# A change to a kernel

A Trainium2 kernel in Tile. Each change is traced through the code before it is run; then its result is given, and at the end why.

## The inputs

From the reference program:

~~~python
kernel_name = 'mk_decoder_preln_d1_seqx_r4_23ee3c'
~~~

The reference program's inputs, by name, type and shape:

~~~text
x: float32 [4, 512, 512]
ctx_512: float32 [4, 512, 128]
L0_attn_weight_qkv: float32 [3072, 512]
L0_attn_weight_proj: float32 [512, 2048]
L0_ffn_gate_w: float32 [8, 512]
L0_ffn_w1: float32 [8, 352, 512]
L0_ffn_w2: float32 [8, 352, 512]
L0_ffn_w3: float32 [8, 512, 352]
L0_ffn_sw1: float32 [704, 512]
L0_ffn_sw2: float32 [704, 512]
L0_ffn_sw3: float32 [512, 704]
~~~

## The kernel

This version passes the check below. Parts that the changes do not touch are left out, as marked.

~~~python
from contextlib import ExitStack
import concourse.bass as bass
import concourse.tile as tile
from concourse import mybir
from concourse.masks import make_causal_mask, make_identity
from concourse._compat import with_exitstack
F32 = mybir.dt.float32
BF16 = mybir.dt.bfloat16
AF = mybir.ActivationFunctionType
ALU = mybir.AluOpType
AX = mybir.AxisListType
PSUM = bass.MemoryType.PSUM
P = 128
B, S, HID = 4, 512, 512
NT = S // P
NC = HID // P
NKV, QPG, D = 4, 4, 128
XKV, XG, XD = 8, 4, 16
E, I = 8, 352
IS = 2 * I
NI = -(-IS // P)
TT = B * NT
NTILE = (2 * B * S + E * (P - 1)) // P
I32 = mybir.dt.int32
IC = [(0, 128), (128, 128), (256, 96)]
EPS = 1e-5
MASK = -3.0e38
@with_exitstack
def decoder_kernel(
# ... lines 30 to 32 left out
    cx: bass.AP,
    wqkvT: bass.AP,
    wprojT: bass.AP,
    gateT: bass.AP,
# ... lines 37 to 41 left out
    sw3T: bass.AP,
    out: bass.AP,
):
    nc = tc.nc
    const = ctx.enter_context(tc.tile_pool(name="const", bufs=1))
    xpool = ctx.enter_context(tc.tile_pool(name="xpool", bufs=1))
    small = ctx.enter_context(tc.tile_pool(name="small", bufs=4))
    ident = const.tile([P, P], F32, tag="ident", name="ident")
    make_identity(nc, ident)
    ident16 = const.tile([P, P], BF16, tag="ident16", name="ident16")
    nc.vector.tensor_copy(ident16, ident)
# ... lines 53 to 57 left out
    nc.gpsimd.memset(ones16, 1.0)
    tri16 = const.tile([P, P], BF16, tag="tri16", name="tri16")
    nc.gpsimd.affine_select(
        out=tri16,
        in_=ones16,
        compare_op=ALU.is_gt,
        fill=0.0,
        base=0,
        pattern=[[1, P]],
        channel_multiplier=-1,
    )
    column = const.tile([P, P], F32, tag="column", name="column")
    nc.gpsimd.iota(
        column,
        pattern=[[1, P]],
        base=0,
        channel_multiplier=0,
        allow_small_or_imprecise_dtypes=True,
    )
    back = const.tile([P, TT], F32, tag="back", name="back")
    nc.gpsimd.iota(
        back,
        pattern=[[1, TT]],
        base=-TT,
        channel_multiplier=0,
        allow_small_or_imprecise_dtypes=True,
    )
    rownum = const.tile([P, 1], F32, tag="rownum", name="rownum")
    nc.gpsimd.iota(
        rownum,
        pattern=[[0, 1]],
        base=0,
        channel_multiplier=1,
        allow_small_or_imprecise_dtypes=True,
    )
    mults = const.tile([P, E, TT], F32, tag="mults", name="mults")
    nc.gpsimd.iota(
        mults,
        pattern=[[0, E], [P, TT]],
        base=0,
        channel_multiplier=0,
        allow_small_or_imprecise_dtypes=True,
    )
    tileno = const.tile([P, NTILE, E], F32, tag="tileno", name="tileno")
    nc.gpsimd.iota(
        tileno,
        pattern=[[1, NTILE], [0, E]],
        base=0,
        channel_multiplier=0,
        allow_small_or_imprecise_dtypes=True,
    )
    mhalf = const.tile([P, NT], F32, tag="mhalf", name="mhalf")
    nc.gpsimd.memset(mhalf, -0.5)
    before = const.tile([P, E, E], F32, tag="before", name="before")
    nc.gpsimd.memset(before, 1.0)
    nc.gpsimd.affine_select(
        out=before,
        in_=before,
        compare_op=ALU.is_gt,
        fill=0.0,
        base=0,
        pattern=[[1, E], [-1, E]],
# ... lines 120 to 143 stand in the diff
            nc.tensor.transpose(t[:, c, :], src[:, c * P : (c + 1) * P], ident)
        copy(dst[:, :, s * P : (s + 1) * P], t)
    QSCALE = float(1.0 / D**0.5)
    OFF = [0, 128, 384, 768]
    late_pj = ctx.enter_context(ExitStack())
    pj = late_pj.enter_context(tc.tile_pool(name="proj", bufs=1, side="right"))
    with ExitStack() as ph:
        wp = ph.enter_context(tc.tile_pool(name="wattn", bufs=1))
        p2 = ph.enter_context(tc.tile_pool(name="a2", bufs=2))
        ps = ph.enter_context(tc.tile_pool(name="aps", bufs=2, space=PSUM))
        nc.sync.dma_start(xb[0], x[0].rearrange("(s p) d -> p s d", p=P))
        wqkv_v = wqkvT.rearrange("(c p) (g w) -> p c g w", p=P, g=NKV)
        wv = wp.tile([P, NC, NKV, D], F32, tag="wv", name="wv")
        for c in range(NC):
            nc.sync.dma_start(wv[:, c], wqkv_v[:, c, :, (QPG + 1) * D :])
        wqk, wpr = [], []
        for g in range(NKV):
            t = wp.tile([P, NC, (QPG + 1) * D], F32, tag=f"wqk{g}", name=f"wqk{g}")
            nc.sync.dma_start(t, wqkv_v[:, :, g, : (QPG + 1) * D])
            wqk.append(t)
            t = pj.tile([P, QPG, HID], F32, tag=f"wpr{g}", name=f"wpr{g}")
            nc.sync.dma_start(
                t,
                wprojT[g * QPG * D : (g + 1) * QPG * D].rearrange(
                    "(h p) d -> p h d", p=P
                ),
            )
            wpr.append(t)
            if g + 1 < B:
                nc.sync.dma_start(
                    xb[g + 1], x[g + 1].rearrange("(s p) d -> p s d", p=P)
                )
        def norm_and_v(b):
            xnT = p2.tile([P, NC, S], F32, tag="xnT", name=f"xnT{b}", bufs=1)
            xn = [
                p2.tile([P, HID], F32, tag="xn", name=f"xn{b}_{s}", bufs=4)
                for s in range(NT)
            ]
            layernorm(b, lambda s: xn[s])
            for s in range(NT):
                transpose_in(ps, xn[s], xnT, s, nc.scalar.copy)
            v = []
            for s in range(NT):
                pv = ps.tile([P, HID], F32, tag="mm", name=f"pv{b}_{s}")
                for c in range(NC):
                    nc.tensor.matmul(
                        pv,
                        lhsT=xnT[:, c, s * P : (s + 1) * P],
                        rhs=wv[:, c].rearrange("p g d -> p (g d)"),
                        start=c == 0,
                        stop=c == NC - 1,
                    )
                vt = p2.tile([P, NKV, D], F32, tag="v", name=f"v{b}_{s}", bufs=5)
                nc.scalar.copy(vt.rearrange("p g d -> p (g d)"), pv)
                v.append(vt)
            return xnT, v
        def project(b, g, h, xnT):
            pq = ps.tile([P, S], F32, tag="mm", name=f"pq{b}_{g}_{h}")
            for c in range(NC):
                nc.tensor.matmul(
                    pq,
                    lhsT=wqk[g][:, c, h * D : (h + 1) * D],
                    rhs=xnT[:, c, :],
                    start=c == 0,
                    stop=c == NC - 1,
                )
            if h == QPG:
                t = p2.tile([P, S], F32, tag="kT", name=f"kT{b}_{g}")
                nc.scalar.copy(t, pq)
            else:
                t = p2.tile([P, S], F32, tag="qT", name=f"qT{b}_{g}_{h}", bufs=3)
                nc.scalar.mul(t, pq, QSCALE)
            return t
        def softmax_rows(b, g, h, qT, kT):
            pr = p2.tile([P, 10 * P], F32, tag="pr", name=f"pr{b}_{g}_{h}")
            nmx = small.tile([P, NT], F32, tag="nmx", name=f"nmx{b}_{g}_{h}")
            sm = small.tile([P, NT], F32, tag="sm", name=f"sm{b}_{g}_{h}")
            for i in range(NT):
                n = (i + 1) * P
                sc = ps.tile([P, S], F32, tag="sc", name=f"sc{b}_{g}_{h}_{i}")
# ... lines 224 to 233 left out
                nc.vector.tensor_reduce(
                    nmx[:, i : i + 1], sc[:, :n], AX.X, ALU.max, negate=True
                )
                nc.scalar.activation(
                    pr[:, OFF[i] : OFF[i] + n],
                    sc[:, :n],
                    AF.Exp,
# ... lines 241 to 243 left out
            rs = small.tile([P, NT], F32, tag="rs", name=f"rs{b}_{g}_{h}")
            nc.vector.reciprocal(rs, sm)
            for i in range(NT):
                q = pr[:, OFF[i] : OFF[i] + (i + 1) * P]
                nc.vector.tensor_scalar(q, q, rs[:, i : i + 1], None, ALU.mult)
            return pr
        def attend(b, g, h, pr, v):
            prT = p2.tile([P, NT, S], F32, tag="prT", name=f"prT{b}_{g}_{h}", bufs=1)
            for i in range(NT):
                t = ps.tile([P, NC, P], F32, tag="t", name=f"tp{b}_{g}_{h}_{i}")
                for j in range(i + 1):
                    nc.tensor.transpose(
                        t[:, j, :], pr[:, OFF[i] + j * P : OFF[i] + (j + 1) * P], ident
                    )
                copy = nc.scalar.copy if i == 1 else nc.vector.tensor_copy
                copy(prT[:, : i + 1, i * P : (i + 1) * P], t[:, : i + 1, :])
            po = ps.tile([P, S], F32, tag="po", name=f"po{b}_{g}_{h}")
            for j in range(NT):
                nc.tensor.matmul(
                    po[:, j * P :],
                    lhsT=v[j][:, g, :],
                    rhs=prT[:, j, j * P :],
                    start=j == 0,
                    stop=j == NT - 1,
                )
            o = pj.tile([P, S], F32, tag="oT", name=f"oT{b}_{g}_{h}", bufs=NKV * QPG)
            nc.scalar.copy(o, po)
            return o
        def add_projection(b, g, outs):
            for s in range(NT):
                pj = ps.tile([P, HID], F32, tag="mm", name=f"pj{b}_{g}_{s}")
                for h in range(QPG):
                    nc.tensor.matmul(
                        pj,
                        lhsT=outs[h][:, s * P : (s + 1) * P],
                        rhs=wpr[g][:, h, :],
                        start=h == 0,
                        stop=h == QPG - 1,
                    )
                nc.vector.tensor_tensor(xb[b][:, s, :], pj, xb[b][:, s, :], ALU.add)
        late = None
        last_outs = []
        def finish(b, g, h, pr, v, outs):
            outs.append(attend(b, g, h, pr, v))
            if h == QPG - 1:
                if b == B - 1:
                    last_outs.append(outs)
                else:
                    add_projection(b, g, outs)
        for b in range(B):
            xnT, v = norm_and_v(b)
            for g in range(NKV):
                kT = project(b, g, QPG, xnT)
                outs = []
                for h in range(QPG):
                    qT = project(b, g, h, xnT)
                    pr = softmax_rows(b, g, h, qT, kT)
                    if late is not None:
                        finish(*late)
                    late = (b, g, h, pr, v, outs)
        finish(*late)
    fpool = ctx.enter_context(tc.tile_pool(name="ffn", bufs=1))
    dram = ctx.enter_context(tc.tile_pool(name="dram", bufs=1, space=bass.MemoryType.DRAM))
    normed = dram.tile([B * S + 1, HID], F32, tag="normed", name="normed")
    probs = fpool.tile([P, TT, E], F32, tag="probs", name="probs")
# ... lines 309 to 322 stand in the diff
        nonlocal sh, sw12, swl, sw3, hT
        sh = late_sh.enter_context(tc.tile_pool(name="shared", bufs=1, side="right"))
        sw12 = sh.tile([P, NC, 2, IS - HALF], F32, tag="sw12", name="sw12")
        swl = sh.tile([P, NC, 2, HALF], F32, tag="swl", name="swl")
# ... lines 327 to 338 stand in the diff
    def group(jobs, bank, name, operands, done):
        held = []
        for k, (lhsT, rhs) in enumerate(operands):
# ... lines 342 to 348 stand in the diff
                    done(held[0])
            jobs.append(job)
# ... lines 351 to 359 stand in the diff
        fn = fnTs[b]
        for j in range(NI - 1):
# ... lines 362 to 371 stand in the diff
                    bank,
                    f"sh{b}_{j}_{k}",
                    [
                        (sw12[:, c, k, j * P : (j + 1) * P], fn[:, c, :])
                        for c in range(NC)
                    ],
                    done,
# ... lines 379 to 389 stand in the diff
            jobs,
            bank,
            f"sh{b}_l",
            [(swl[:, c].rearrange("p k i -> p (k i)"), fn[:, c, :]) for c in range(NC)],
            both,
        )
        for s in range(NT):
            cols = slice(s * P, (s + 1) * P)
            group(
                jobs,
                bank,
                f"sy{b}_{s}",
                [(hT[j][:, cols], sw3[:, j, :]) for j in range(NI - 1)]
                + [(hT[NI - 1][HALF:, cols], sw3[HALF:, NI - 1, :])],
                add_to(b, s, True),
            )
        return jobs
    with ExitStack() as ph:
        p1 = ph.enter_context(tc.tile_pool(name="c1", bufs=1))
        p2 = ph.enter_context(tc.tile_pool(name="c2", bufs=2))
        ps = ph.enter_context(tc.tile_pool(name="cps", bufs=1, space=PSUM))
        NB = 4
        NU = B * XKV
        qTs = [p1.tile([P, S], F32, tag=f"qT{n}", name=f"cqT{n}") for n in range(NB)]
        kTs = [p1.tile([P, S], F32, tag=f"kT{n}", name=f"ckT{n}") for n in range(NB)]
        vpad = [
            p1.tile([P, NT, XKV, 32], F32, tag=f"vpad{n}", name=f"vpad{n}") for n in range(2)
# ... lines 417 to 439 stand in the diff
            return t[:, n * P : (n + 1) * P]
# ... lines 441 to 478 stand in the diff
            s, gp = divmod(step, 2)
            if step == 0:
                nmxs[n] = p2.tile([P, NT, XG], F32, tag="nmx", name=f"cnmx{n}")
            scs = [single(f"s1_{n}_{step}_{i}") for i in range(2)]
# ... lines 483 to 489 stand in the diff
                        start=True,
                        stop=True,
                    )
                )
# ... lines 494 to 513 stand in the diff
            q, k = qTs[n % NB], kTs[n % NB]
            t, gp = divmod(step, 2)
            scs = [
                ps.tile([P, S], F32, tag="s2", name=f"s2_{n}_{step}_{i}", bufs=3)
                for i in range(2)
            ]
            ws = [
                p2.tile([P, S], F32, tag="w", name=f"w{n}_{step}_{i}", bufs=10)
                for i in range(2)
            ]
# ... lines 524 to 530 stand in the diff
                        start=True,
                        stop=True,
                    )
# ... lines 534 to 545 stand in the diff
                    start=t == 0,
                    stop=t == NT - 1,
# ... lines 548 to 596 stand in the diff
                        start=c == 0,
# ... lines 598 to 636 stand in the diff
                bank,
                f"pl{s}",
                [
                    (last_outs[g][h][:, s * P : (s + 1) * P], wpr[g][:, h, :])
                    for g in range(NKV)
                    for h in range(QPG)
                ],
                add_to(B - 1, s),
            )
        def run(some, count):
            for job in some[:count]:
# ... lines 648 to 663 stand in the diff
                run(fill, len(fill))
                late_pj.close()
                open_shared()
            mm1, mm2, after = [], [], []
            if 0 <= m < NU:
                ws, exps = weights(m, mstep, mm2)
                after.append(exps)
            if n < NU:
                after.append(row_maxima(n, step, mm1))
            for j in range(2):
                for mm in (mm2, mm1):
                    if mm:
# ... lines 676 to 691 stand in the diff
                last = None
            if 0 < n <= NU and step == 0:
# ... lines 694 to 704 stand in the diff
                if mstep % 2 == 0:
                    held = ws
# ... lines 707 to 728 stand in the diff
    w1all = wall.tile([P, E, NC, I], F32, tag="w1all", name="w1all")
    w2all = wall.tile([P, E, NC, I], F32, tag="w2all", name="w2all")
    slots, gains = [], []
    with ExitStack() as ph:
        ps = ph.enter_context(tc.tile_pool(name="dps", bufs=1, space=PSUM))
        pd = ph.enter_context(ExitStack())
        p2 = pd.enter_context(tc.tile_pool(name="d2", bufs=1))
        sel = p2.tile([P, TT, E], BF16, tag="sel", name="sel")
        nc.vector.tensor_scalar(sel, ranks, 1.5, None, ALU.is_lt)
        pos = ps.tile([P, TT, E], F32, tag="pos", name="pos")
        nc.tensor.matmul(pos, lhsT=tri16, rhs=sel, start=True, stop=False)
        for d in range(1, TT):
            nc.tensor.matmul(
                pos[:, d:, :],
                lhsT=ones16,
                rhs=sel[:, : TT - d, :],
                start=False,
                stop=d == TT - 1,
            )
        tot = ps.tile([P, E], F32, tag="tot", name="tot")
        for d in range(TT):
            nc.tensor.matmul(
                tot, lhsT=ones16, rhs=sel[:, d, :], start=d == 0, stop=d == TT - 1
            )
        full = p2.tile([P, E, TT], F32, tag="full", name="full")
        nc.vector.tensor_tensor(
            full, tot.unsqueeze(2).to_broadcast([P, E, TT]), mults, ALU.is_gt
        )
        ntile = p2.tile([P, E], F32, tag="ntile", name="ntile")
        nc.vector.tensor_reduce(ntile, full, AX.X, ALU.add)
        ahead = p2.tile([P, E, E], F32, tag="ahead", name="ahead")
        nc.vector.tensor_tensor(
            ahead, before, ntile.unsqueeze(1).to_broadcast([P, E, E]), ALU.mult
        )
        first = p2.tile([P, E], F32, tag="first", name="first")
        nc.vector.tensor_reduce(first, ahead, AX.X, ALU.add)
        end = p2.tile([P, E], F32, tag="end", name="end")
        nc.vector.tensor_tensor(end, first, ntile, ALU.add)
        past = p2.tile([P, NTILE, E], F32, tag="past", name="past")
        nc.vector.tensor_tensor(
            past, tileno, end.unsqueeze(1).to_broadcast([P, NTILE, E]), ALU.is_ge
        )
        whose = p2.tile([P, NTILE], F32, tag="whose", name="whose")
        nc.vector.tensor_reduce(whose, past, AX.X, ALU.add)
        owner = fpool.tile([P, NTILE], I32, tag="owner", name="owner")
        nc.vector.tensor_scalar(owner, whose, float(E - 1), None, ALU.min)
        nc.vector.tensor_scalar(first, first, float(P), None, ALU.mult)
        slot = p2.tile([P, TT, E], F32, tag="slot", name="slot")
        nc.vector.tensor_tensor(
            slot, pos, first.unsqueeze(1).to_broadcast([P, TT, E]), ALU.add
        )
        for k in range(2):
            mine = p2.tile([P, TT, E], F32, tag="mine", name=f"mine{k}")
            nc.vector.scalar_tensor_tensor(
                mine, ranks, float(k), slot, ALU.is_equal, ALU.mult
            )
            at = p2.tile([P, TT], F32, tag="at", name=f"at{k}")
            nc.vector.tensor_reduce(at, mine, AX.X, ALU.add)
            t = fpool.tile([P, TT], I32, tag=f"slots{k}", name=f"slots{k}")
            nc.vector.tensor_copy(t, at)
            slots.append(t)
            nc.vector.scalar_tensor_tensor(
                mine, ranks, float(k), probs, ALU.is_equal, ALU.mult
            )
            t = fpool.tile([P, TT], F32, tag=f"gains{k}", name=f"gains{k}")
            nc.vector.tensor_reduce(t, mine, AX.X, ALU.add)
# ... lines 795 to 799 left out
        parts = []
        for op, value in ((ALU.bitwise_and, P - 1), (ALU.arith_shift_right, 7)):
# ... lines 802 to 805 left out
            parts.append(f)
        place, tile_ = parts
        pick = ps.tile([P, 5, NTILE], F32, tag="pick", name="pick")
        tiles = tileno[:, :, 0]
        for k in range(2):
            half = slice(k * TT, (k + 1) * TT)
# ... lines 812 to 814 left out
            nc.vector.tensor_tensor(
                in_tile,
                tiles.unsqueeze(1).to_broadcast([P, TT, NTILE]),
                tile_[:, half].unsqueeze(2).to_broadcast([P, TT, NTILE]),
                ALU.is_equal,
            )
            nc.vector.tensor_tensor(
                at_place,
                column.unsqueeze(1).to_broadcast([P, TT, P]),
                place[:, half].unsqueeze(2).to_broadcast([P, TT, P]),
                ALU.is_equal,
            )
            nc.vector.tensor_scalar(nums[:, :, 0], in_tile, rownum, None, ALU.mult)
            nc.vector.tensor_tensor(
                nums[:, :, 1],
                in_tile,
                back.unsqueeze(2).to_broadcast([P, TT, NTILE]),
                ALU.mult,
            )
            rest = gains[k]
            for i in range(3):
                g = p2.tile([P, TT], BF16, tag=f"g{i}", name=f"g{k}_{i}")
                nc.vector.tensor_copy(g, rest)
                nc.vector.tensor_tensor(
                    nums[:, :, 2 + i],
                    in_tile,
                    g.unsqueeze(2).to_broadcast([P, TT, NTILE]),
                    ALU.mult,
                )
                if i < 2:
                    left = p2.tile([P, TT], F32, tag=f"left{i}", name=f"left{k}_{i}")
                    nc.vector.tensor_tensor(left, rest, g, ALU.subtract)
# ... lines 847 to 856 left out
        nc.vector.tensor_scalar(own, pick[:, 0], float(B * S), None, ALU.add)
        picked = fpool.tile([P, NTILE], I32, tag="picked", name="picked")
        nc.vector.scalar_tensor_tensor(picked, pick[:, 1], float(P), own, ALU.mult, ALU.add)
        gain = fpool.tile([P, NTILE], F32, tag="gain", name="gain")
        nc.vector.tensor_copy(gain, pick[:, 2])
        nc.vector.tensor_tensor(gain, pick[:, 3], gain, ALU.add)
        nc.vector.tensor_tensor(gain, pick[:, 4], gain, ALU.add)
        pd.close()
        rx = ctx.enter_context(tc.tile_pool(name="rx", bufs=2))
        for e in range(E):
            nc.sync.dma_start(w1all[:, e], w1T[e].rearrange("(c p) i -> p c i", p=P))
            nc.sync.dma_start(w2all[:, e], w2T[e].rearrange("(c p) i -> p c i", p=P))
        for job in shared_jobs(
            B - 1, lambda name: ps.tile([P, S], F32, tag="fill", name=name, bufs=4)
        ):
            job()
    late_sh.close()
    rows = out.rearrange("b s d -> (b s) d")
    with ExitStack() as ph:
        wl = ph.enter_context(tc.tile_pool(name="wall3", bufs=1, side="right"))
        p2 = ph.enter_context(tc.tile_pool(name="r2", bufs=2))
        ps = ph.enter_context(tc.tile_pool(name="rps", bufs=2, space=PSUM))
        w3all = wl.tile([P, E, len(IC), HID], F32, tag="w3all", name="w3all")
        for e in range(E):
# ... lines 881 to 884 left out
        def enter(t):
            xg = rx.tile([P, HID], F32, tag="xg", name=f"xg{t}", bufs=4)
            nc.gpsimd.indirect_dma_start(
                out=xg,
                out_offset=None,
                in_=normed,
                in_offset=bass.IndirectOffsetOnAxis(ap=picked[:, t : t + 1], axis=0),
            )
            xT = rx.tile([P, NC, P], F32, tag="xT", name=f"xT{t}")
            transpose_in(ps, xg, xT, 0, nc.scalar.copy)
            loads, (e,) = nc.values_load_multi_w_load_instructions(
                owner[0:1, t : t + 1],
                engines=[mybir.EngineType.PE],
                min_val=0,
                max_val=E - 1,
                skip_runtime_bounds_check_because="a count of at most E - 1 by its minimum",
                bass_reorder=False,
            )
            for i in loads:
                tc.keep_in_program_order(i)
            h1 = ps.tile([P, I], F32, tag="h1", name=f"h1_{t}")
            h2 = ps.tile([P, I], F32, tag="h2", name=f"h2_{t}")
            for h, w in ((h1, w1all), (h2, w2all)):
                for c in range(NC):
                    nc.tensor.matmul(
                        h,
                        lhsT=xT[:, c, :],
                        rhs=w[:, e, c, :],
                        start=c == 0,
                        stop=c == NC - 1,
                    )
            sl = p2.tile([P, I], F32, tag="sl", name=f"sl{t}")
            nc.scalar.activation(sl, h1, AF.Silu)
            hm = p2.tile([P, I], F32, tag="hm", name=f"hm{t}", bufs=BEHIND + 2)
            nc.vector.tensor_tensor(hm, h2, sl, ALU.mult)
            return t, e, hm
        def leave(t, e, hm):
            ht = ps.tile([P, len(IC), P], F32, tag="ht", name=f"ht{t}", bufs=1)
            for ic, (i0, m) in enumerate(IC):
                nc.tensor.transpose(ht[:m, ic, :], hm[:, i0 : i0 + m], ident)
            hT = p2.tile([P, len(IC), P], F32, tag="hT", name=f"hT{t}")
            nc.vector.tensor_copy(hT[:, 0:2, :], ht[:, 0:2, :])
            nc.vector.tensor_copy(hT[: I - 256, 2, :], ht[: I - 256, 2, :])
            y = ps.tile([P, HID], F32, tag="y", name=f"y{t}", bufs=1)
            for ic, (_, m) in enumerate(IC):
                nc.tensor.matmul(
                    y,
                    lhsT=hT[:m, ic, :],
# ... lines 933 to 937 left out
            nc.scalar.activation(yo, y, AF.Copy, scale=gain[:, t : t + 1])
            nc.gpsimd.indirect_dma_start(
# ... lines 940 to 943 left out
                bounds_check=B * S - 1,
                oob_is_err=False,
                compute_op=ALU.add,
# ... lines 947 to 949 left out
        for t in range(NTILE):
            late.append(enter(t))
# ... lines 952 to 967 left out
):
# ... lines 969 to 971 left out
    laid = {
        "x": x,
        "cx": ctx_512,
        "wqkvT": np.swapaxes(L0_attn_weight_qkv, 0, 1),
        "wprojT": np.swapaxes(L0_attn_weight_proj, 0, 1),
        "gateT": np.swapaxes(L0_ffn_gate_w, 0, 1),
# ... lines 978 to 982 left out
        "sw3T": np.swapaxes(L0_ffn_sw3, 0, 1),
    }
    nc = bacc.Bacc("TRN2", target_bir_lowering=False, num_devices=1)
    arrays, args = {}, []
    for name, a in laid.items():
        a = np.ascontiguousarray(a)
        arrays[f"in_{name}"] = a
        args.append(
            nc.dram_tensor(
# ... lines 992 to 994 left out
    args.append(nc.dram_tensor("out_0", (B, S, HID), F32, kind="ExternalOutput").ap())
    with tile.TileContext(nc) as tc:
        decoder_kernel(tc, *args)
    r = run_bass_kernel_spmd(nc, [arrays], core_ids=[0])
    return r.results[0]["out_0"]
~~~

## The check

Each version is built for the chip and then run in the instruction-level simulator with its race detector on. The run must end, and the outputs must be finite and agree with the reference within bounds. A version can fail by a data race, a semaphore race, a deadlock, NaN or inf, wrong values, a read of memory that it has not written, or a refusal by the build. The simulator fills memory that was never written with NaN and refuses most reads of bytes that still belong to an earlier tile. Tile gives a tile its slot at its first write; tiles of one tag take their slots in the order in which the code first writes them, while other ready work may be reordered; a deadlock over slots is found when the kernel is built.

## Change 1, to the kernel above

~~~diff
--- before.py
+++ after.py
@@ -120,24 +120,29 @@
         channel_multiplier=0,
     )
     xb = [xpool.tile([P, NT, HID], F32, tag=f"x{b}", name=f"x{b}") for b in range(B)]
-    def layernorm(b, dst, engine=nc.vector):
+    def norm_parts(b, dst, vector, gpsimd, engine):
         mv = small.tile([P, NT, 2], F32, tag="mv", name=f"mv{b}")
-        for s in range(NT):
+        def moments(s):
             st = small.tile([P, 6], F32, tag="st", name=f"st{b}_{s}")
-            nc.vector.bn_stats(st, xb[b][:, s, :])
-            nc.vector.bn_aggr(mv[:, s, :], st)
-        rstd = small.tile([P, NT], F32, tag="rstd", name=f"rstd{b}")
-        nc.vector.tensor_scalar(rstd, mv[:, :, 1], EPS, None, ALU.add)
-        nc.gpsimd.tensor_tensor(rstd, rstd, mhalf, ALU.pow)
-        for s in range(NT):
-            engine.tensor_scalar(
-                dst(s),
-                xb[b][:, s, :],
-                mv[:, s, 0:1],
-                rstd[:, s : s + 1],
-                ALU.subtract,
-                ALU.mult,
-            )
+            vector.bn_stats(st, xb[b][:, s, :])
+            vector.bn_aggr(mv[:, s, :], st)
+        def apply():
+            rstd = small.tile([P, NT], F32, tag="rstd", name=f"rstd{b}")
+            vector.tensor_scalar(rstd, mv[:, :, 1], EPS, None, ALU.add)
+            gpsimd.tensor_tensor(rstd, rstd, mhalf, ALU.pow)
+            for s in range(NT):
+                engine.tensor_scalar(
+                    dst(s),
+                    xb[b][:, s, :],
+                    mv[:, s, 0:1],
+                    rstd[:, s : s + 1],
+                    ALU.subtract,
+                    ALU.mult,
+                )
+        return [lambda s=s: moments(s) for s in range(NT)] + [apply]
+    def layernorm(b, dst):
+        for part in norm_parts(b, dst, nc.vector, nc.gpsimd, nc.vector):
+            part()
     def transpose_in(ps, src, dst, s, copy):
         t = ps.tile([P, NC, P], F32, tag="t", name="t")
         for c in range(NC):
@@ -309,14 +314,19 @@
     ranks = fpool.tile([P, TT, E], F32, tag="ranks", name="ranks")
     gate = fpool.tile([P, NC, E], F32, tag="gate", name="gate")
     pinned = False
-    def matmul(*args, **kw):
-        i = nc.tensor.matmul(*args, **kw)
-        if pinned:
-            tc.keep_in_program_order(i)
-    def transpose(*args, **kw):
-        i = nc.tensor.transpose(*args, **kw)
-        if pinned:
-            tc.keep_in_program_order(i)
+    class Ordered:
+        def __init__(self, engine):
+            self.engine = engine
+        def __getattr__(self, name):
+            def call(*args, **kw):
+                i = getattr(self.engine, name)(*args, **kw)
+                if pinned:
+                    tc.keep_in_program_order(i)
+                return i
+            return call
+    tensor, vector, scalar, gpsimd, sync = (
+        Ordered(e) for e in (nc.tensor, nc.vector, nc.scalar, nc.gpsimd, nc.sync)
+    )
     HALF = P // 2
     late_sh = ctx.enter_context(ExitStack())
     def open_shared():
@@ -327,12 +337,12 @@
         sw3 = sh.tile([P, NI, HID], F32, tag="sw3", name="sw3")
         for k, w in enumerate((sw1T, sw2T)):
             w = w.rearrange("(c p) i -> p c i", p=P)
-            nc.sync.dma_start(sw12[:, :, k, :], w[:, :, : IS - HALF])
-            nc.sync.dma_start(swl[:, :, k, :], w[:, :, IS - HALF :])
-        nc.sync.dma_start(
+            sync.dma_start(sw12[:, :, k, :], w[:, :, : IS - HALF])
+            sync.dma_start(swl[:, :, k, :], w[:, :, IS - HALF :])
+        sync.dma_start(
             sw3[:, : NI - 1, :], sw3T[: IS - HALF].rearrange("(c p) d -> p c d", p=P)
         )
-        nc.sync.dma_start(sw3[HALF:, NI - 1, :], sw3T[IS - HALF :])
+        sync.dma_start(sw3[HALF:, NI - 1, :], sw3T[IS - HALF :])
         hT = [sh.tile([P, S], F32, tag=f"hT{j}", name=f"shT{j}") for j in range(NI)]
     sh = sw12 = swl = sw3 = hT = None
     fnTs = {}
@@ -342,7 +352,7 @@
             def job(k=k, lhsT=lhsT, rhs=rhs):
                 if k == 0:
                     held.append(bank(name))
-                matmul(
+                tensor.matmul(
                     held[0], lhsT=lhsT, rhs=rhs, start=k == 0, stop=k == len(operands) - 1
                 )
                 if k == len(operands) - 1:
@@ -351,9 +361,9 @@
     def add_to(b, s, store=False):
         def add(t):
             xs = xb[b][:, s, :]
-            nc.vector.tensor_tensor(xs, t, xs, ALU.add)
+            vector.tensor_tensor(xs, t, xs, ALU.add)
             if store:
-                nc.sync.dma_start(out[b, s * P : (s + 1) * P, :], xs)
+                sync.dma_start(out[b, s * P : (s + 1) * P, :], xs)
         return add
     def shared_jobs(b, bank):
         jobs = []
@@ -362,10 +372,10 @@
             sl = []
             def gate_(t, j=j, sl=sl):
                 sl.append(sh.tile([P, S], F32, tag="sl", name=f"sl{b}_{j}", bufs=2))
-                nc.scalar.activation(sl[0], t, AF.Tanh, scale=0.5)
-                nc.vector.scalar_tensor_tensor(sl[0], sl[0], 1.0, t, ALU.add, ALU.mult)
+                scalar.activation(sl[0], t, AF.Tanh, scale=0.5)
+                vector.scalar_tensor_tensor(sl[0], sl[0], 1.0, t, ALU.add, ALU.mult)
             def mul(t, j=j, sl=sl):
-                nc.vector.scalar_tensor_tensor(hT[j], t, 0.5, sl[0], ALU.mult, ALU.mult)
+                vector.scalar_tensor_tensor(hT[j], t, 0.5, sl[0], ALU.mult, ALU.mult)
             for k, done in enumerate((gate_, mul)):
                 group(
                     jobs,
@@ -379,11 +389,11 @@
                 )
         def both(t):
             sl = sh.tile([P, S], F32, tag="sl", name=f"sl{b}_l", bufs=2)
-            nc.scalar.activation(sl[:HALF], t[:HALF], AF.Tanh, scale=0.5)
-            nc.vector.scalar_tensor_tensor(
+            scalar.activation(sl[:HALF], t[:HALF], AF.Tanh, scale=0.5)
+            vector.scalar_tensor_tensor(
                 sl[HALF:], sl[:HALF], 1.0, t[:HALF], ALU.add, ALU.mult
             )
-            nc.vector.scalar_tensor_tensor(
+            vector.scalar_tensor_tensor(
                 hT[NI - 1][HALF:], t[HALF:], 0.5, sl[HALF:], ALU.mult, ALU.mult
             )
         group(
@@ -417,23 +427,23 @@
         ]
         rows0 = p1.tile([XG, S], F32, tag="rows0", name="rows0")
         rows1 = p1.tile([XG, S], F32, tag="rows1", name="rows1")
-        nc.gpsimd.memset(rows0, 0.0)
-        nc.gpsimd.memset(rows1, 1.0)
-        nc.sync.dma_start(normed[B * S : B * S + 1], rows0[0:1, :])
+        gpsimd.memset(rows0, 0.0)
+        gpsimd.memset(rows1, 1.0)
+        sync.dma_start(normed[B * S : B * S + 1], rows0[0:1, :])
         for t in qTs + kTs + vpad:
-            nc.gpsimd.memset(t, 0.0)
+            gpsimd.memset(t, 0.0)
         for t in vpad:
-            nc.gpsimd.memset(t[:, :, :, XD : XD + 1], 1.0)
+            gpsimd.memset(t[:, :, :, XD : XD + 1], 1.0)
         def heads(t):
             return t.rearrange("(h r) s -> h r s", r=32)
         for t in kTs:
-            nc.sync.dma_start(heads(t)[:, XD, :], rows1)
+            sync.dma_start(heads(t)[:, XD, :], rows1)
         ctxs = []
         for b in range(B):
             t = p1.tile([P, NT, XKV * XD], F32, tag=f"ctx{b}", name=f"ctx{b}")
-            nc.sync.dma_start(t, cx[b].rearrange("(s p) d -> p s d", p=P))
+            sync.dma_start(t, cx[b].rearrange("(s p) d -> p s d", p=P))
             ctxs.append(t)
-        nc.sync.dma_start(gate, gateT.rearrange("(c p) e -> p c e", p=P))
+        sync.dma_start(gate, gateT.rearrange("(c p) e -> p c e", p=P))
         def single(name):
             return ps.tile([P, S], F32, tag="s1", name=name, bufs=3)
         def quarter(t, n):
@@ -441,38 +451,41 @@
         xnTs, ctxTs = {}, {}
         def enter(b):
             xn = p2.tile([P, NT, HID], F32, tag="xn", name=f"cxn{b}", bufs=1)
-            layernorm(b, lambda s: xn[:, s, :], nc.vector if b == 0 else nc.gpsimd)
-            nc.gpsimd.tensor_copy(
-                vpad[b % 2][:, :, :, 0:XD],
-                ctxs[b].rearrange("p s (k d) -> p s k d", d=XD),
+            parts = norm_parts(
+                b, lambda s: xn[:, s, :], vector, gpsimd, vector if b == 0 else gpsimd
             )
             ctxT = p2.tile([P, S], F32, tag="ctxT", name=f"ctxT{b}", bufs=1)
             xnT = p2.tile([P, NC, S], F32, tag="xnT", name=f"cxnT{b}", bufs=1)
             ctxTs[b], xnTs[b] = ctxT, xnT
+            def values():
+                gpsimd.tensor_copy(
+                    vpad[b % 2][:, :, :, 0:XD],
+                    ctxs[b].rearrange("p s (k d) -> p s k d", d=XD),
+                )
             def keys():
                 t = single(f"tc{b}")
                 for s in range(NT):
-                    transpose(quarter(t, s), ctxs[b][:, s, :], ident)
-                nc.scalar.copy(ctxT, t)
+                    tensor.transpose(quarter(t, s), ctxs[b][:, s, :], ident)
+                scalar.copy(ctxT, t)
             def tokens(s):
                 t = single(f"tx{b}_{s}")
                 for c in range(NC):
-                    transpose(quarter(t, c), xn[:, s, c * P : (c + 1) * P], ident)
-                nc.scalar.copy(
+                    tensor.transpose(quarter(t, c), xn[:, s, c * P : (c + 1) * P], ident)
+                scalar.copy(
                     xnT[:, :, s * P : (s + 1) * P],
                     t.rearrange("p (c d) -> p c d", c=NC),
                 )
-            return [keys] + [lambda s=s: tokens(s) for s in range(NT)]
+            return parts + [values], [keys] + [lambda s=s: tokens(s) for s in range(NT)]
         def prepare(n):
             b, kv = divmod(n, XKV)
             q, k = heads(qTs[n % NB]), heads(kTs[n % NB])
             r = (kv % 2) * 64
-            nc.sync.dma_start(q[:, XD, :], rows0)
+            sync.dma_start(q[:, XD, :], rows0)
             for h in range(XG):
-                nc.sync.dma_start(
+                sync.dma_start(
                     q[h, 0:XD, :], xnTs[b][r + h * XD : r + (h + 1) * XD, kv // 2, :]
                 )
-                nc.sync.dma_start(k[h, 0:XD, :], ctxTs[b][kv * XD : (kv + 1) * XD, :])
+                sync.dma_start(k[h, 0:XD, :], ctxTs[b][kv * XD : (kv + 1) * XD, :])
         nmxs = {}
         def row_maxima(n, step, mm):
             q, k = qTs[n % NB], kTs[n % NB]
@@ -483,7 +496,7 @@
             for i in range(2):
                 r = 32 * (2 * gp + i)
                 mm.append(
-                    lambda i=i, r=r: matmul(
+                    lambda i=i, r=r: tensor.matmul(
                         scs[i],
                         lhsT=q[r : r + 32, s * P : (s + 1) * P],
                         rhs=k[r : r + 32, :],
@@ -494,20 +507,20 @@
             def reduce():
                 for i in range(2):
                     h = 2 * gp + i
-                    nc.vector.tensor_reduce(
+                    vector.tensor_reduce(
                         nmxs[n][:, s, h : h + 1], scs[i], AX.X, ALU.max, negate=True
                     )
             return reduce
         def shift(n):
             t = single(f"tm{n}")
-            transpose(
+            tensor.transpose(
                 t[: NT * XG, 0:P], nmxs.pop(n).rearrange("p s h -> p (s h)"), ident
             )
             m = p2.tile([NT * XG, P], F32, tag="m", name=f"cm{n}")
-            nc.vector.tensor_copy(m, t[: NT * XG, 0:P])
+            vector.tensor_copy(m, t[: NT * XG, 0:P])
             q = heads(qTs[n % NB])
             for s in range(NT):
-                nc.sync.dma_start(
+                sync.dma_start(
                     q[:, XD, s * P : (s + 1) * P], m[s * XG : (s + 1) * XG, :]
                 )
         def weights(n, step, mm):
@@ -524,7 +537,7 @@
             for i in range(2):
                 r = 32 * (2 * gp + i)
                 mm.append(
-                    lambda i=i, r=r: matmul(
+                    lambda i=i, r=r: tensor.matmul(
                         scs[i],
                         lhsT=k[r : r + 32, t * P : (t + 1) * P],
                         rhs=q[r : r + 32, :],
@@ -534,12 +547,12 @@
                 )
             def exps():
                 for i in range(2):
-                    nc.scalar.activation(ws[i], scs[i], AF.Exp, scale=1.0 / XD**0.5)
+                    scalar.activation(ws[i], scs[i], AF.Exp, scale=1.0 / XD**0.5)
             return ws, exps
         def gather(n, po, ws, t):
             b, kv = divmod(n, XKV)
             for h in range(XG):
-                matmul(
+                tensor.matmul(
                     po[32 * h : 32 * (h + 1), :],
                     lhsT=vpad[b % 2][:, t, kv, :],
                     rhs=ws[h],
@@ -548,49 +561,53 @@
                 )
         def take(n, po):
             oT = p2.tile([P, S], F32, tag="oT", name=f"coT{n}")
-            nc.scalar.copy(oT, po)
+            scalar.copy(oT, po)
             return oT
         def add_heads(n, oT):
             b, kv = divmod(n, XKV)
             t = single(f"to{n}")
             for s in range(NT):
-                transpose(quarter(t, s), oT[:, s * P : (s + 1) * P], ident)
+                tensor.transpose(quarter(t, s), oT[:, s * P : (s + 1) * P], ident)
             t = t.rearrange("p (s g d) -> p s g d", s=NT, d=32)
             rs = p2.tile([P, NT, XG], F32, tag="rs", name=f"crs{n}")
-            nc.vector.reciprocal(rs, t[:, :, :, XD])
+            vector.reciprocal(rs, t[:, :, :, XD])
             o = p2.tile([P, NT, XG, XD], F32, tag="o", name=f"co{n}")
-            nc.vector.tensor_tensor(
+            vector.tensor_tensor(
                 o,
                 t[:, :, :, 0:XD],
                 rs.unsqueeze(3).to_broadcast([P, NT, XG, XD]),
                 ALU.mult,
             )
             xs = xb[b][:, :, kv * 64 : (kv + 1) * 64]
-            nc.gpsimd.tensor_tensor(xs, xs, o.rearrange("p s g d -> p s (g d)"), ALU.add)
+            gpsimd.tensor_tensor(xs, xs, o.rearrange("p s g d -> p s (g d)"), ALU.add)
         def route(b):
             xn = p2.tile([P, NT, HID], F32, tag="xn", name=f"fxn{b}", bufs=1)
-            fnTs[b] = sh.tile([P, NC, S], F32, tag="fnT", name=f"fnT{b}")
-            layernorm(b, lambda s: xn[:, s, :], nc.vector if b == B - 1 else nc.gpsimd)
-            nc.sync.dma_start(
-                normed[b * S : (b + 1) * S].rearrange("(s p) d -> p s d", p=P), xn
+            parts = norm_parts(
+                b, lambda s: xn[:, s, :], vector, gpsimd, vector if b == B - 1 else gpsimd
             )
             def tokens(s):
+                if s == 0:
+                    fnTs[b] = sh.tile([P, NC, S], F32, tag="fnT", name=f"fnT{b}")
                 t = single(f"tf{b}_{s}")
                 for c in range(NC):
-                    transpose(quarter(t, c), xn[:, s, c * P : (c + 1) * P], ident)
-                nc.scalar.copy(
+                    tensor.transpose(quarter(t, c), xn[:, s, c * P : (c + 1) * P], ident)
+                scalar.copy(
                     fnTs[b][:, :, s * P : (s + 1) * P],
                     t.rearrange("p (c d) -> p c d", c=NC),
                 )
-            return [lambda s=s: tokens(s) for s in range(NT)]
-        def logits(b):
+                if s == NT - 1:
+                    sync.dma_start(
+                        normed[b * S : (b + 1) * S].rearrange("(s p) d -> p s d", p=P), xn
+                    )
+            return parts, [lambda s=s: tokens(s) for s in range(NT)]
+        def logits(b, then):
             held = []
             def part(s):
                 if s == 0:
                     t = bank(f"lg{b}")[:, 0 : NT * E]
                     held.append(t.rearrange("p (s e) -> p s e", e=E))
                 for c in range(NC):
-                    matmul(
+                    tensor.matmul(
                         held[0][:, s, :],
                         lhsT=fnTs[b][:, c, s * P : (s + 1) * P],
                         rhs=gate[:, c, :],
@@ -598,39 +615,45 @@
                         stop=c == NC - 1,
                     )
                 if s == NT - 1:
-                    choose(b, held[0])
+                    then(held[0])
             return [lambda s=s: part(s) for s in range(NT)]
         def choose(b, lg):
+            full = [P, NT, E, E]
             mx = small.tile([P, NT], F32, tag="gmx", name=f"gmx{b}")
-            nc.vector.tensor_reduce(mx, lg, AX.X, ALU.max)
             pb = small.tile([P, NT, E], F32, tag="pb", name=f"pb{b}")
-            nc.vector.tensor_tensor(
-                pb, lg, mx.unsqueeze(2).to_broadcast([P, NT, E]), ALU.subtract
-            )
-            nc.scalar.activation(pb, pb, AF.Exp)
-            nc.vector.tensor_reduce(mx, pb, AX.X, ALU.add)
-            nc.vector.reciprocal(mx, mx)
-            nc.vector.tensor_tensor(
-                pb, pb, mx.unsqueeze(2).to_broadcast([P, NT, E]), ALU.mult
-            )
-            full = [P, NT, E, E]
+            gt = small.tile(full, F32, tag="gt", name=f"gt{b}", bufs=1)
+            ge = small.tile(full, F32, tag="ge", name=f"ge{b}", bufs=1)
             mine = pb.unsqueeze(3).to_broadcast(full)
             theirs = pb.unsqueeze(2).to_broadcast(full)
-            gt = small.tile(full, F32, tag="gt", name=f"gt{b}", bufs=1)
-            ge = small.tile(full, F32, tag="ge", name=f"ge{b}", bufs=1)
-            nc.vector.tensor_tensor(gt, theirs, mine, ALU.is_gt)
-            nc.vector.tensor_tensor(ge, theirs, mine, ALU.is_ge)
-            nc.vector.tensor_tensor(
-                ge, ge, before.unsqueeze(1).to_broadcast(full), ALU.mult
-            )
-            nc.vector.tensor_tensor(gt, gt, ge, ALU.max)
-            mine = slice(b * NT, (b + 1) * NT)
-            nc.vector.tensor_reduce(ranks[:, mine, :], gt, AX.X, ALU.add)
-            nc.vector.tensor_copy(probs[:, mine, :], pb)
+            these = slice(b * NT, (b + 1) * NT)
+            def exp():
+                vector.tensor_reduce(mx, lg, AX.X, ALU.max)
+                vector.tensor_tensor(
+                    pb, lg, mx.unsqueeze(2).to_broadcast([P, NT, E]), ALU.subtract
+                )
+                scalar.activation(pb, pb, AF.Exp)
+            def divide():
+                vector.tensor_reduce(mx, pb, AX.X, ALU.add)
+                vector.reciprocal(mx, mx)
+                vector.tensor_tensor(
+                    pb, pb, mx.unsqueeze(2).to_broadcast([P, NT, E]), ALU.mult
+                )
+                vector.tensor_copy(probs[:, these, :], pb)
+            def compare():
+                vector.tensor_tensor(gt, theirs, mine, ALU.is_gt)
+                vector.tensor_tensor(ge, theirs, mine, ALU.is_ge)
+            def count():
+                vector.tensor_tensor(
+                    ge, ge, before.unsqueeze(1).to_broadcast(full), ALU.mult
+                )
+                vector.tensor_tensor(gt, gt, ge, ALU.max)
+                vector.tensor_reduce(ranks[:, these, :], gt, AX.X, ALU.add)
+            exp()
+            return [divide, compare, count]
         LAG = 11
         def bank(name):
             return ps.tile([P, S], F32, tag="fill", name=name)
-        jobs, fill, po, last, oT, due = [], [], None, None, None, 0
+        jobs, fill, po, last, oT = [], [], None, None, None
         for s in range(NT):
             group(
                 fill,
@@ -648,16 +671,16 @@
                 if job is not None:
                     job()
             del some[:count]
+        moments, turn = enter(0)
+        run(moments, len(moments))
         pinned = True
-        first = enter(0)
         run(fill, 8)
-        while first:
-            run(first, 1)
+        while turn:
+            run(turn, 1)
             run(fill, 1)
         prepare(0)
         run(fill, 4)
-        entering, late_mm = [], None
-        for i in range(NU * 8 + LAG + 6):
+        for i in range(NU * 8 + LAG + 1):
             n, step = divmod(i, 8)
             m, mstep = divmod(i - LAG, 8)
             if i == 8 * XKV:
@@ -676,16 +699,14 @@
                         mm[j]()
             for f in after:
                 f()
-            if m < 0 or n >= NU:
+            if m < 0:
+                run(fill, 1)
+            elif i < 8 * XKV:
+                if mstep % 4 == 0 or len(fill) > 8 * XKV - i:
+                    run(fill, 2)
+            elif mstep % 2 == 0 or n >= NU:
                 run(fill, 2)
-            elif mstep % 2 == 0:
-                if i < 8 * XKV:
-                    run(fill, -(-2 * len(fill) // (8 * XKV - i)))
-                else:
-                    due += 9 if fill else 0
-                    run(fill, due // 4)
-                    due %= 4
-            if m >= 0 and last is not None and mstep % 2 == 1:
+            if last is not None and mstep % 2 == 1:
                 gather(*last)
                 if last[3] == NT - 1:
                     oT = (last[0], take(last[0], last[1]))
@@ -694,11 +715,14 @@
                 shift(n - 1)
             if n < NU - 1 and step == 3:
                 prepare(n + 1)
-            if n < NU and n // XKV + 1 < B:
-                if n % XKV == XKV - 3 and step == 1:
-                    entering = enter(n // XKV + 1)
-                if n % XKV == XKV - 1 or n % XKV == XKV - 2 and step >= 6:
-                    run(entering, 1)
+            b, u = divmod(n, XKV)
+            if b < B - 1:
+                if u == XKV - 4 and step == 0:
+                    moments, turn = enter(b + 1)
+                if u >= XKV - 4 and moments:
+                    run(moments, 1)
+                if u == XKV - 1 or u == XKV - 2 and step >= 6:
+                    run(turn, 1)
             if 0 <= m < NU:
                 if mstep == 0:
                     nextpo = ps.tile([P, S], F32, tag="po", name=f"cpo{m}")
@@ -707,22 +731,31 @@
                 else:
                     po = nextpo
                     last = (m, po, held + ws, mstep // 2)
-            if oT is not None and mstep == 3:
+            if oT is not None and (mstep == 3 or m == NU):
                 add_heads(*oT)
-                if oT[0] % XKV == XKV - 1:
+                if oT[0] % XKV == XKV - 1 and oT[0] < NU - 1:
                     b = oT[0] // XKV
-                    if b == B - 1:
-                        pinned = False
-                    jobs += [None] * 3 + route(b)
+                    parts, tokens = route(b)
+                    jobs += parts + [None] * 4
+                    for job in tokens:
+                        jobs += [job, None]
                     def more(b=b):
-                        fill.extend(logits(b))
-                        if b < B - 1:
-                            fill.extend(shared_jobs(b, bank))
+                        fill.extend(logits(b, lambda lg: jobs.extend(choose(b, lg))))
+                        fill.extend(shared_jobs(b, bank))
                     jobs.append(more)
                 oT = None
-            if jobs and mstep % 2 == 0:
-                run(jobs, 1)
+            run(jobs, 1)
         run(jobs, len(jobs))
+        parts, tokens = route(B - 1)
+        run(parts, len(parts))
+        run(fill, len(fill) - 16)
+        for job in tokens:
+            job()
+            run(fill, 2)
+        chosen = []
+        for job in logits(B - 1, lambda lg: chosen.extend(choose(B - 1, lg))):
+            job()
+        run(chosen, len(chosen))
         run(fill, len(fill))
         pinned = False
     wall = ctx.enter_context(tc.tile_pool(name="wall", bufs=1))
~~~

### Trace

Step 1, the hunks in order.
- `layernorm` becomes `norm_parts`, a list of five closures (four `moments`, one `apply`). Tags `mv`, `st`, `rstd` of `small` (bufs 4).
- `matmul`/`transpose` become the class `Ordered` over five engines, which calls `tc.keep_in_program_order` while `pinned`.
- `open_shared`, `group`, `add_to` and `shared_jobs` go through the wrappers.
- The cross-attention set-up (memsets, DMAs) goes through the wrappers.
- `enter` returns two lists. Tags `xn`, `ctxT`, `xnT`, buffers `vpad`.
- `prepare`, `row_maxima`, `shift`, `weights`, `gather`, `take`, `add_heads`: wrappers only.
- `route` returns parts and tokens; `fnT` (bufs 1) is made in `tokens(0)`, and `normed` is stored in `tokens(3)`.
- `logits` takes `then`; `choose` is split into `exp` plus three closures.
- The loop becomes `range(NU * 8 + LAG + 1)`; the rates of `fill` change; `turn` and `moments` are new lists.
- A tail after the loop runs `route(B - 1)`, part of `fill`, `logits(B - 1)`, then the rest of `fill`.

Step 2, names. `call` in `Ordered` reads `pinned` from the enclosing function, so the value at call time is used. `more(b=b)` and the lambdas over `s` bind their values. `late_mm` and `due` are dropped, and no printed line still reads them. Nothing wrong here.

Step 3, what pinning means. After `pinned = True`, every wrapped instruction keeps its program place on its engine. A tile's slot is then safe only if each access of the slot's former tile comes earlier in program order than the new tile's first write. If a former access sits later on the same engine, the engine waits for itself. The tags below are tested by that rule.

Step 4, `xn` (bufs 1). `enter(1)` is called at n=4, step 0, i=32; moments run at i=32 to 35, `apply` at 36, `values` at 37. `turn` runs at i=54 to 58 (u=6 from step 6, then u=7), so cxn1 is read last at 58. `route(0)` follows `add_heads` of unit 7 at i=78 (gather at 76); moments 78 to 81, `apply` writes fxn0 at 82. Four `None` take 83 to 86, tokens run at 87, 89, 91, 93, the last with the DMA to `normed`; `more` is at 95. `enter(2)` begins at 96 and writes cxn2 at 100. No overlap in program order.

Step 5, `ctxT` and `xnT` (bufs 1). `prepare(7)` reads batch 0's at i=51; `keys` of batch 1 writes at 54; `prepare(8)` reads at 59, after the fifth job at 58. Closed by `u == XKV - 2 and step >= 6`.

Step 6, the first `fill`. It has 4 × 16 = 64 jobs: 8 + 5 + 4 before the loop, 11 while m<0, 36 in i=11 to 63. Anything left would be drained at i=64 by `run(fill, len(fill))` before `late_pj.close()`.

Step 7, `fnT` (bufs 1) against queued readers. `more` adds 4 logits jobs and `shared_jobs`: with NI = 6, ten groups of 4 (40), `sh_l` 4, and four `sy` groups of 6 (24), in all 72, of which the first 48 read `fnT`. From i=64 two jobs run whenever `mstep % 2 == 0`, that is at odd i.
- `more(0)` at 95, first run at 97. `tokens(0)` of `route(1)` is at 151; 28 runs, the one at 151 included since it stands before `run(jobs, 1)`, give 56 ≥ 48.
- `more(1)` at 159 with 8 left, 80 in all; fnT1's readers end at job 56. `tokens(0)` of `route(2)` at 215 follows 28 runs = 56. Exactly enough.
- `more(2)` at 223 with 16 left, 88 in all.
So `fnT` holds inside the loop.

Step 8, the end of the loop. From 225 to 255 there are 16 runs, 32 jobs, 56 left. From i=256, `n >= NU` gives two per trip for 12 trips, 24 jobs, so 32 are left at the loop's end.

Step 9, does the loop still reach the last gather? The last i is 267, where m=32 and mstep=0. `last = (31, po, held + ws, 3)` is set at i=266 (mstep 7), after that trip's gather. At 267 the test `mstep % 2 == 1` is false. The old loop reached mstep 1 and 3; this one does not. Hence the fourth quarter of unit 31 is never gathered, `oT` stays `None`, and `add_heads` for unit 31 never runs. Columns 448 to 511 of `xb[3]` would lack their attention term.

Step 10, the tail. `run(jobs, len(jobs))` has nothing: `choose(2)`'s three closures were spent soon after its logits. `route(B - 1)` runs its parts. `run(fill, len(fill) - 16)` runs 16 of 32. The 16 left all belong to `sy2_*` (the last 24 jobs): `sy2_0` is done, and `sy2_1` has 2 of 6. All of fnT2's readers are behind, so `tokens(0)` may take that slot.

Each of four tokens is followed by `run(fill, 2)`: 8 more jobs. Of the 24 `sy` jobs 16 are done: `sy2_0` six, `sy2_1` six, `sy2_2` four. Eight remain: two of `sy2_2` and six of `sy2_3`. This remainder comes straight from 16 − 8 and does not rest on the earlier rates.

Step 11, the bank. `bank` is `ps.tile([P, S], F32, tag="fill", name=name)` from a pool with bufs=1; PSUM has eight banks, used as s1 3, s2 3, po 1, fill 1. Does `logits(B - 1)` open this tag while `sy2_2` is open? Its `part(0)` calls `bank(f"lg{b}")` and issues `tensor.matmul(held[0][:, s, :], ...)`. `sy2_2`'s tile was first written by its job 0, and its `done` runs only on job 5, by `if k == len(operands) - 1`. Jobs 4 and 5 are still in `fill`, which runs only after the logits and `run(chosen, len(chosen))`.

The order on TensorE is thus: `sy2_2` jobs 0 to 3, the 16 matmuls of lg3, then `sy2_2` jobs 4 and 5. lg3's first matmul needs the only `fill` slot; that slot is released only after jobs 4 and 5 and the `add` that reads the bank. `pinned` is still True (it falls on the line after the last `run(fill, len(fill))`), so jobs 4 and 5 may not pass lg3. The cycle is closed on one engine.

Step 12, could anything loosen it? The tag has one slot, and `sy2_2` has the earlier first write, so it holds the slot. Only unpinned matmuls could be moved forward, and these go through `tensor`, an `Ordered`. The Trainium skill's PSUM page would forbid sharing a bank and quadrant between two open groups with start flags anyway, but Tile gives no shared slot here.

Step 13, remaining places. `gt`/`ge` (bufs 1) are written and read in consecutive jobs; `lg` is read only in `exp()`, at once after the logits; `w` (bufs 10) has at most eight live tiles. These close.

Step 14, weighing. Two faults: the missing last gather leaves out unit 31's attention term, and the single `fill` bank is asked for by lg3 while `sy2_2` has two pinned matmuls still to come. The second holds on every schedule and is met when slots are given at build, before any value exists. The forecast is a deadlock over the `fill` slot.

Verdict before the run: it deadlocks (chance of passing: 3 in 100).

### Result

The version deadlocked.

~~~text
DeadlockException: Deadlock detected!
Tile lg3_10873 (needed by I-10874, InstMatmult from kernel.py::322) is waiting for a slot of tag 'fill' of pool 'cps' (bufs=1); all of that tag's slots are held by sy2_2_10861.
If the tiles on a line above must be live at the same time, raise bufs= for their tag or give some of them another tag.
  line 1029, in kernel: with tile.TileContext(nc) as tc:
~~~

## Trying a fix

Steps 10 and 11 found it: lg3 (I-10874) needs the one `fill` slot of `cps`, held by sy2_2 with two of its six matmuls queued behind. The reserve 16 − 8 cuts that group; 14 − 8 leaves sy2_3 whole. Step 9's missing trip is mended too.

~~~diff
--- before.py
+++ after.py
@@ -681,5 +681,5 @@
         prepare(0)
         run(fill, 4)
-        for i in range(NU * 8 + LAG + 1):
+        for i in range(NU * 8 + LAG + 2):
             n, step = divmod(i, 8)
             m, mstep = divmod(i - LAG, 8)
@@ -749,5 +749,5 @@
         parts, tokens = route(B - 1)
         run(parts, len(parts))
-        run(fill, len(fill) - 16)
+        run(fill, len(fill) - 14)
         for job in tokens:
             job()
~~~

The added trip, i = 268, gathers unit 31 and calls `add_heads`, and leaves 30 jobs in `fill`. Sixteen run before the tokens and eight among them, so sy2_2 is complete and sy2_3 unopened when lg3 takes the bank. fnT2's readers are still all done before `tokens(0)`. No tag or space is added. The remaining risk is a race or an ordering cycle that the deadlock hid among the newly pinned instructions. Chance of passing: 88 in 100.

The patched version passed the check.

The run confirms that the two hunks together pass the check; it was not run on a chip. No run tested either hunk alone. The patch cures the fault: `sy2_2` ends before lg3 opens the bank. Six jobs instead of eight remain to follow the last logits, and the 14 is tied to the group size. Drawing lg3's tile from `single` would be another way.

## Why change 1 failed

The deciding rule comes from the code and the message: with one slot, a pinned first write of a new tile must not stand before an access of the tile that holds the slot, where that access is pinned behind it on the same engine or otherwise waits for it.

Before the change, `fill.extend(logits(b))` queued the logits behind whole groups, and `pinned` became False at `B - 1`.

The second fault has its own rule: a loop that gathers one stage late must run until the trip in which the last gather's condition holds, or code after the loop must issue that gather.

On a chip. The build stops while the instructions are being ordered, so no program exists and nothing reaches a chip.

The trace in hindsight. The forecast of a deadlock was right. Steps 10 and 11 decided it, and their counts hold, as do the 72 jobs per batch, the 28 runs up to each `tokens(0)` and the 32 jobs left at the loop's end.

Step 3 states its rule too strictly in saying "safe only if". An access of the former tile that stands later in program order on another engine closes a cycle only if it waits, directly or indirectly, for the new tile's first write. The case of one engine, which step 11 uses, holds.

The result settles the doubt of step 12 whether reordering could loosen the cycle. It does not settle step 9, which rests on the code: `LAG + 1` ends at trip 267 with `mstep` 0, before the last gather. The patched version adds trip 268, where the gather and `add_heads` both run, so 30 jobs are left there. Its pass agrees with step 9 but does not prove it, since no run had the bank mended and the trip still missing. The pass does show that the tags closed in steps 4 to 7 and 13 cause no deadlock in the patched version.

To carry over. When work moves out of a job queue to run between slices of that queue under pinned order, count where the slice stops: if it stops inside a group, and the rest of the group is pinned behind the moved work on the same engine or otherwise waits for it, the moved work must not need a tile of that group's tag unless a slot of the tag is free or can be freed without the rest of the group.
